# A change to a kernel

A Trainium2 kernel in Tile for eight cores. Each change is traced through the code before it is run; then its result is given, and at the end why.

## The inputs

From the reference program:

~~~python
kernel_name = 'mk_cond_seq_d2_seqx_r4_ef5251'
~~~

The reference program's inputs, by name, type and shape, before any split over the cores:

~~~text
x: bfloat16 [64, 64, 256]
cond_1024: bfloat16 [64, 256]
L0_cond_W_qkv: bfloat16 [256, 768]
L0_cond_b_qkv: bfloat16 [768]
L0_cond_W_proj: bfloat16 [256, 256]
L0_cond_b_proj: bfloat16 [256]
L0_cond_W_fc1: bfloat16 [256, 1024]
L0_cond_b_fc1: bfloat16 [1024]
L0_cond_W_fc2: bfloat16 [1024, 256]
L0_cond_b_fc2: bfloat16 [256]
L0_cond_W_ada: bfloat16 [256, 1536]
L0_cond_b_ada: bfloat16 [1536]
L1_cond_w_proj: bfloat16 [512, 256]
L1_cond_b_proj: bfloat16 [512]
L1_cond_rms_weight: bfloat16 [256]
~~~

## The kernel

This version passes the check below.

~~~python
from contextlib import ExitStack
import concourse.tile as tile
from concourse import mybir
from concourse.replica_groups import get_dma_mask_from_physical, logical_to_physical_core_id
BF = mybir.dt.bfloat16
F32 = mybir.dt.float32
U32 = mybir.dt.uint32
ALU = mybir.AluOpType
ACT = mybir.ActivationFunctionType
AX = mybir.AxisListType
NT = 4
MAGIC = 12582912.0
SLOTS = {"s": 4, "A0": 1, "A1": 1, "B": 1}
WARM = 4200
CHOICE = {}
BONUS = {}
COLS = dict(zT=256, kP=512, qP=512, vP=1024, A=1024, B=512, pn=128, sel=512, av=544, oP=256, pr=512, z2T=256, f1=1536,
            f2=1024, growP=1024, b1P=1024, pbP=512, wqP=512, embP=1024)
FILL = {"kP", "qP", "vP", "A", "B", "pr", "f1", "f2"}
def plan(ops):
    by = {o["name"]: o for o in ops}
    users = {o["name"]: [] for o in ops}
    for o in ops:
        for d in o["deps"]:
            users[d].append(o["name"])
    tail = {}
    def rank(n):
        if n not in tail:
            tail[n] = by[n]["dur"] + BONUS.get(n, 0) + max([rank(u) + 150 for u in users[n]], default=by[n]["after"])
        return tail[n]
    for o in ops:
        rank(o["name"])
    end, free, mode, seq, cols = {}, {}, {}, [], []
    held = {k: [] for k in SLOTS}
    left = [o["name"] for o in ops]
    while left:
        cand = []
        for n in left:
            o = by[n]
            if any(d not in end for d in o["deps"]):
                continue
            t = max([free.get(o["eng"], 0), o["at"]])
            for d in o["deps"]:
                e = by[d]["eng"]
                t = max(t, end[d] + (0 if e == o["eng"] == "PE" else 200 if e == "PE" else 140))
            ok = True
            for tag in o["takes"]:
                h = held[tag]
                if len(h) < SLOTS[tag]:
                    continue
                outs = [max(end[r] for r in rel) + 150 for rel in h if all(r in end for r in rel)]
                if not outs:
                    ok = False
                    break
                t = max(t, min(outs))
            if ok:
                cand.append((t, n))
        t0 = min(c[0] for c in cand)
        eng = by[min(cand)[1]]["eng"]
        t, n = max(((t, n) for t, n in cand if by[n]["eng"] == eng and t <= t0 + 80), key=lambda c: (tail[c[1]], -c[0]))
        o = by[n]
        dur = o["dur"]
        fill = 0
        if o["eng"] == "PE":
            slot = free.get("PE", 0)
            for tag in o["takes"]:
                h = held[tag]
                if len(h) >= SLOTS[tag]:
                    slot = max(slot, min(max(end[r] for r in rel) + 150 for rel in h if all(r in end for r in rel)))
            if o["takes"] and o["fill"]:
                seen = sum(c for e, c in cols if e > t - 3400)
                fill = int(max(0, min((t - slot - 60) // 256, (WARM - seen + 511) // 512)))
            cols.append((t + dur, o["cols"] + 512 * fill))
        if o["eng"] == "PE" and mode.get("PE") != o["mode"]:
            dur += 108
            mode["PE"] = o["mode"]
        for tag in o["takes"]:
            h = held[tag]
            if len(h) >= SLOTS[tag]:
                done = [(max(end[r] for r in rel), i) for i, rel in enumerate(h) if all(r in end for r in rel)]
                h.pop(min(done)[1])
            h.append(o["rel"])
        end[n] = t + dur
        free[o["eng"]] = t + dur
        seq.append((fill, n))
        left.remove(n)
    return seq
def input_shard_spec():
    dp = ("core_a", "core_b", "hbm")
    return {"x": (dp, None, None), "cond_1024": (dp, None)}
def kernel(tc: tile.TileContext, ins: dict, outs: list) -> None:
    nc = tc.nc
    V, S, T, G = nc.vector, nc.scalar, nc.tensor, nc.gpsimd
    out = outs[0]
    ET = mybir.EngineType
    with tc.sbuf_pool(name="const", bufs=1) as cp, tc.psum_pool(name="ps", bufs=4) as pp, tc.psum_pool(
        name="psl", bufs=1
    ) as pl:
        def ps(shape, dt=F32):
            return pp.tile(shape, dt, name="s")
        def sb(shape, dt, name):
            return cp.tile(shape, dt, name=name)
        every = [sb([128, 8, 256], BF, f"every{t}") for t in range(NT)]
        with tc.manual_schedule(engines={ET.PE, ET.Activation, ET.DVE, ET.Pool, ET.SP}), ExitStack() as stack:
            ident = sb([128, 128], BF, "ident")
            V.memset(ident[:], 1.0)
            busy = sb([128, 512], BF, "busy")
            V.memset(busy[:].bitcast(U32), 0)
            b1 = sb([128, 1024], BF, "b1")
            V.memset(b1[:].bitcast(U32), 0)
            c_sb = sb([8, 256], BF, "c_sb")
            nc.sync.dma_start(out=c_sb[:], in_=ins["cond_1024"][:, :])
            w_ada = sb([128, 2, 1536], BF, "w_ada")
            ada_in = ins["L0_cond_W_ada"][:, :].rearrange("(k p) f -> p k f", p=128)
            nc.sync.dma_start(out=w_ada[:, :, 0:512], in_=ada_in[:, :, 0:512])
            x_sb = sb([128, NT, 256], BF, "x_sb")
            xin = ins["x"][:, :, :].rearrange("(t b) n f -> (b n) t f", b=2)
            nc.sync.dma_start(out=x_sb[:, 0:2, :], in_=xin[:, 0:2, :])
            def load_w(name, cols, kt):
                w = sb([128, kt, cols], BF, "w_" + name)
                nc.sync.dma_start(out=w[:], in_=ins[name][:, :].rearrange("(k p) f -> p k f", p=128))
                return w
            def load_row(name, n, eng=nc.sync):
                r = sb([1, n], BF, "r_" + name)
                eng.dma_start(out=r[:], in_=ins[name][:].unsqueeze(0))
                return r
            r_ada = load_row("L0_cond_b_ada", 1536, nc.scalar)
            r_qkv = load_row("L0_cond_b_qkv", 768, nc.scalar)
            w_qkv = load_w("L0_cond_W_qkv", 768, 2)
            nc.sync.dma_start(out=x_sb[:, 2:4, :], in_=xin[:, 2:4, :])
            nc.sync.dma_start(out=w_ada[:, :, 512:1536], in_=ada_in[:, :, 512:1536])
            w_pr = load_w("L0_cond_W_proj", 256, 2)
            bp8 = sb([8, 256], BF, "bp8")
            nc.sync.dma_start(out=bp8[:], in_=ins["L0_cond_b_proj"][:].partition_broadcast(8))
            nc.sync.dma_start(out=b1[32:33, :], in_=ins["L0_cond_b_fc1"][:].unsqueeze(0))
            w_l1 = load_w("L1_cond_w_proj", 256, 4)
            w_f1 = load_w("L0_cond_W_fc1", 1024, 2)
            b28 = sb([8, 256], BF, "b28")
            nc.sync.dma_start(out=b28[:], in_=ins["L0_cond_b_fc2"][:].partition_broadcast(8))
            bl1 = sb([8, 512], BF, "bl1")
            nc.sync.dma_start(out=bl1[:], in_=ins["L1_cond_b_proj"][:].partition_broadcast(8))
            rms8 = sb([8, 256], BF, "rms8")
            nc.sync.dma_start(out=rms8[:], in_=ins["L1_cond_rms_weight"][:].partition_broadcast(8))
            w_f2 = load_w("L0_cond_W_fc2", 256, 8)
            G.affine_select(
                out=ident[:], in_=ident[:], pattern=[[-1, 128]], base=0, channel_multiplier=1,
                compare_op=ALU.is_equal, fill=0.0,
            )
            warm = ps([128, 512])
            for _ in range(8):
                T.matmul(warm[:], busy[:, 0:128], busy[:], start=True, stop=True)
            ones = sb([1, 8], BF, "ones")
            V.memset(ones[:], 1.0)
            twos = sb([1, 8], BF, "twos")
            V.memset(twos[:], 2.0)
            mhalf = sb([128, 4], F32, "mhalf")
            V.memset(mhalf[:], -0.5)
            ones32 = sb([128, 128], F32, "ones32")
            V.memset(ones32[:], 1.0)
            nm = [sb([128, 128], BF, f"nm{t}") for t in range(NT)]
            for n in nm:
                V.memset(n[:].bitcast(U32), 0)
            sel = sb([128, 8, 64], BF, "sel")
            vbf = sb([128, NT * 544], BF, "vbk")
            vbk = vbf[:].rearrange("p (t b j a d) -> p t b j a d", t=NT, b=2, j=8, a=2, d=17)
            V.memset(vbf[:].bitcast(U32), 0)
            for r in range(2):
                rr = slice(64 * r, 64 * r + 64)
                G.tensor_copy(sel[rr, :, :], ident[rr, 64 * r : 64 * r + 8].unsqueeze(2).to_broadcast([64, 8, 64]))
            G.memset(sel[32:33, :, :], 1.0)
            for par in range(2):
                G.memset(vbk[64 * par : 64 * par + 64, :, :, :, par, 16:17].rearrange("p t b j o -> p (t b j) o"), 1.0)
            ops = []
            D = {}
            def E_(name, default):
                return {"DVE": V, "POOL": G, "ACT": S}[CHOICE[name]] if name in CHOICE else default
            def copy(name, default, dst, src):
                e = E_(name, default)
                (e.copy if e is S else e.tensor_copy)(dst, src)
            def op(name, eng, dur, deps, fn, takes=(), rel=(), at=0, mode="128", after=0, alt=None):
                if name in CHOICE:
                    eng, dur = CHOICE[name], alt[CHOICE[name]]
                ops.append(
                    dict(name=name, eng=eng, dur=dur, alt=alt, deps=list(deps), fn=fn, takes=list(takes), rel=list(rel), at=at,
                         mode=mode, after=after, cols=COLS.get(name.rstrip("0123"), 0),
                         fill=name.rstrip("0123") in FILL)
                )
            def fill(p):
                for _ in range(D["fill"]):
                    T.matmul(p, busy[:, 0:128], busy[:, 0 : p.free_size()], start=True, stop=True)
            def bias_T(p, row, two, ms):
                for i, m in enumerate(ms):
                    T.matmul(
                        p[:, i, :], row[:, 128 * m : 128 * m + 128], two[:], start=(i == 0), stop=False,
                        skip_group_check=True,
                    )
            def main_T(p, w, rhs, ms):
                for i, m in enumerate(ms):
                    for k in range(2):
                        T.matmul(
                            p[:, i, :], w[:, k, 128 * m : 128 * m + 128], rhs[:, k, :], start=False, stop=(k == 1),
                            skip_group_check=True,
                        )
            def tr256(name, src):
                def fn():
                    D[name] = ps([128, 2, 128], BF)
                    for k in range(2):
                        T.transpose(D[name][:, k, :], src[:, 128 * k : 128 * k + 128], ident[:])
                return fn
            def tr8(name, src):
                def fn():
                    D[name] = ps([128, 2, 8], BF)
                    for k in range(2):
                        T.transpose(D[name][:, k, :], src[:, 128 * k : 128 * k + 128], ident[0:8, 0:8])
                return fn
            mask = sb([128, 4], F32, "mask")
            op("mask", "DVE", 202, [], lambda: V.tensor_reduce(
                mask[:], ident[:].rearrange("p (r v i) -> p v r i", r=2, v=4), axis=AX.XY, op=ALU.add), at=3300)
            th = sb([8, 256], F32, "th")
            op("tanh", "ACT", 307, [], lambda: S.activation(th[:], c_sb[:], ACT.Tanh, scale=0.5), at=3080)
            sil = sb([8, 256], BF, "sil")
            op("sil", "DVE", 335, ["tanh"], lambda: V.scalar_tensor_tensor(
                sil[:], th[:], 1.0, c_sb[:], op0=ALU.add, op1=ALU.mult))
            silT = sb([128, 2, 8], BF, "silT")
            op("silP", "PE", 60, ["sil"], tr8("silP", sil), ["s"], ["silT"], mode="8", at=4338)
            op("silT", "ACT", 64, ["silP"], lambda: S.copy(silT[:], D["silP"][:]))
            def ada(name, ms):
                def fn():
                    D[name] = ps([128, 4, 8])
                    bias_T(D[name], r_ada, twos, ms)
                    main_T(D[name], w_ada, silT, ms)
                return fn
            def idle(n):
                def fn():
                    p = ps([128, 512])
                    for _ in range(n):
                        T.matmul(p[:], busy[:, 0:128], busy[:], start=True, stop=True)
                return fn
            op("idle", "PE", 860, ["ada1"], idle(4), ["s"], ["idle"])
            s1p = sb([128, 2, 8], F32, "s1p")
            sh1 = sb([128, 2, 8], BF, "sh1")
            op("ada1", "PE", 330, ["silT"], ada("ada1", [2, 3, 0, 1]), ["s"], ["s1p", "sh1"], at=4900)
            op("s1p", "DVE", 81, ["ada1"], lambda: V.tensor_scalar(
                s1p[:], D["ada1"][:, 0:2, :], 0.5, 1.0, op0=ALU.mult, op1=ALU.add))
            op("sh1", "DVE", 81, ["ada1"], lambda: V.tensor_scalar(
                sh1[:], D["ada1"][:, 2:4, :], 0.5, None, op0=ALU.mult))
            s2p = sb([128, 2, 8], F32, "s2p")
            sh2 = sb([128, 2, 8], BF, "sh2")
            op("ada2", "PE", 476, ["silT"], ada("ada2", [8, 9, 6, 7]), ["s"], ["s2p", "sh2"], at=8500)
            op("s2p", "DVE", 81, ["ada2"], lambda: V.tensor_scalar(
                s2p[:], D["ada2"][:, 0:2, :], 0.5, 1.0, op0=ALU.mult, op1=ALU.add))
            op("sh2", "DVE", 81, ["ada2"], lambda: V.tensor_scalar(
                sh2[:], D["ada2"][:, 2:4, :], 0.5, None, op0=ALU.mult))
            def qvb():
                D["qvb"] = ps([128, 4, 8])
                bias_T(D["qvb"], r_qkv, ones, [0, 1, 4, 5])
                main_T(D["qvb"], w_qkv, sh1, [0, 1, 4, 5])
            qb = sb([128, 2, 8], F32, "qb")
            vb = sb([128, 2, 8], BF, "vb")
            op("qvb", "PE", 430, ["sh1"], qvb, ["s"], ["qb", "vb"], at=6300)
            op("qb", "DVE", 81, ["qvb"], lambda: V.tensor_copy(qb[:], D["qvb"][:, 0:2, :]))
            op("vb", "DVE", 81, ["qvb"], lambda: V.tensor_copy(vb[:], D["qvb"][:, 2:4, :]))
            grow = sb([8, 4, 256], BF, "grow")
            gate = sb([128, NT, 4, 256], BF, "gate")
            ab = sb([128, NT, 2, 256], BF, "ab")
            def growP():
                p = D["growP"] = ps([8, 2, 256])
                cs = [512, 1280]
                for i, c0 in enumerate(cs):
                    T.matmul(
                        p[:, i, :], twos[:], r_ada[:, c0 : c0 + 256], start=(i == 0), stop=False, skip_group_check=True
                    )
                for i, c0 in enumerate(cs):
                    for k in range(2):
                        T.matmul(
                            p[:, i, :], silT[:, k, :], w_ada[:, k, c0 : c0 + 256], start=False, stop=(k == 1),
                            skip_group_check=True,
                        )
            def token_rows(dst, rows, i):
                def fn():
                    t, b = i // 2, i % 2
                    row = rows[i : i + 1, :, :].rearrange("p g f -> p (g f)")
                    nc.sync.dma_start(
                        out=dst[64 * b : 64 * b + 64, t, :, :].rearrange("p g f -> p (g f)"),
                        in_=row.unsqueeze(1).to_broadcast([1, 64, row.shape[-1]]),
                    )
                return fn
            op("growP", "PE", 1000, ["silT"], growP, ["s"], ["grow"], at=8500)
            op("grow", "ACT", 478, ["growP"], lambda: S.activation(grow[:, 0:2, :], D["growP"][:], ACT.Copy, scale=0.5))
            def pbP():
                p = D["pbP"] = ps([8, 256])
                for k in range(2):
                    T.matmul(p[:], vb[:, k, :], w_pr[:, k, :], start=(k == 0), stop=(k == 1))
            pb = sb([8, 256], BF, "pb")
            op("pbP", "PE", 260, ["vb"], pbP, ["s"], ["pb"], at=10000)
            op("pb", "DVE", 331, ["pbP"], lambda: V.tensor_tensor(pb[:], D["pbP"][:], bp8[:], op=ALU.add))
            op("gb1", "POOL", 625, ["pb", "grow"], lambda: G.tensor_tensor(
                grow[:, 2, :], pb[:], grow[:, 0, :], op=ALU.mult))
            op("gb2", "POOL", 625, ["grow"], lambda: G.tensor_tensor(
                grow[:, 3, :], b28[:], grow[:, 1, :], op=ALU.mult), at=11800)
            for i in range(8):
                op(f"gate{i}", "SP", 555, ["gb1", "gb2"], token_rows(gate, grow, i))
                op(f"gateok{i}", f"dma{i}", 2200, [f"gate{i}"], lambda: None)
            for h in range(2):
                def b1P(h=h):
                    f = slice(512 * h, 512 * h + 512)
                    p = D[f"b1P{h}"] = ps([8, 512])
                    for k in range(2):
                        T.matmul(p[:], sh2[:, k, :], w_f1[:, k, f], start=(k == 0), stop=(k == 1))
                op(f"b1P{h}", "PE", 500, ["sh2"], b1P, ["s"], [f"b1{h}"], at=11600)
                op(f"b1{h}", "ACT", 478, [f"b1P{h}"], lambda h=h: copy(
                    f"b1{h}", S, b1[0:8, 512 * h : 512 * h + 512], D[f"b1P{h}"][:]), alt={"DVE": 600})
            wabs = sb([128, 1], F32, "wabs")
            wjunk = sb([128, 1024], BF, "wjunk")
            wflat = w_l1[:].rearrange("p m k -> p (m k)")
            op("wabs", "ACT", 1040, [], lambda: S.activation(wjunk[:], wflat, ACT.Abs, accum_out=wabs[:]), at=9800)
            def wsumP():
                D["wsum"] = ps([128, 1])
                T.matmul(D["wsum"][:], ones32[:], wabs[:], start=True, stop=True)
            wmean = sb([128, 1], F32, "wmean")
            wsc = sb([128, 1], F32, "wsc")
            op("wsum", "PE", 110, ["wabs"], wsumP, ["s"], ["wmean"], mode="f")
            op("wmean", "DVE", 65, ["wsum"], lambda: V.tensor_scalar(
                wmean[:], D["wsum"][:], 1.0 / 131072.0, 1e-5, op0=ALU.mult, op1=ALU.max))
            op("wsc", "DVE", 75, ["wmean"], lambda: V.reciprocal(wsc[:], wmean[:]))
            wr = sb([128, 1024], F32, "wr")
            wi = sb([128, 1024], BF, "wi")
            wq = sb([128, 4, 256], BF, "wq")
            wqf = wq[:].rearrange("p m k -> p (m k)")
            op("wr", "POOL", 1085, ["wsc"], lambda: G.tensor_scalar(wr[:], wflat, wsc[:], MAGIC, op0=ALU.mult, op1=ALU.add))
            op("wi", "POOL", 1085, ["wr"], lambda: G.tensor_scalar(wi[:], wr[:], 1.0, -MAGIC, op0=ALU.mult, op1=ALU.add))
            op("wq", "DVE", 330, ["wi"], lambda: V.tensor_scalar(wqf, wi[:], 1.0, -1.0, op0=ALU.min, op1=ALU.max))
            cmx = sb([8, 1], F32, "cmx")
            cinv = sb([8, 1], F32, "cinv")
            csc = sb([8, 1], F32, "csc")
            fac = sb([8, 1], F32, "fac")
            op("cmx", "DVE", 335, [], lambda: V.tensor_reduce(
                cmx[:], c_sb[:], axis=AX.X, op=ALU.max, apply_absolute_value=True), at=3200)
            op("cinv", "DVE", 69, ["cmx"], lambda: V.tensor_scalar(
                cinv[:], cmx[:], 1e-5, 1.0 / 127.0, op0=ALU.max, op1=ALU.mult))
            op("csc", "DVE", 75, ["cinv"], lambda: V.reciprocal(csc[:], cinv[:]))
            op("fac", "DVE", 69, ["cinv", "wmean"], lambda: V.tensor_tensor(fac[:], cinv[:], wmean[0:8, :], op=ALU.mult))
            cr = sb([8, 256], F32, "cr")
            ci = sb([8, 256], BF, "ci")
            cq = sb([8, 256], BF, "cq")
            op("cr", "POOL", 445, ["csc"], lambda: G.tensor_scalar(cr[:], c_sb[:], csc[:], MAGIC, op0=ALU.mult, op1=ALU.add))
            op("ci", "POOL", 445, ["cr"], lambda: G.tensor_scalar(ci[:], cr[:], 1.0, -MAGIC, op0=ALU.mult, op1=ALU.add))
            op("cq", "DVE", 140, ["ci"], lambda: V.tensor_scalar(cq[:], ci[:], 127.0, -128.0, op0=ALU.min, op1=ALU.max))
            wqT = sb([128, 2, 512], BF, "wqT")
            for k in range(2):
                def wqP(k=k):
                    p = D[f"wqP{k}"] = ps([128, 512], BF)
                    for m in range(4):
                        T.transpose(p[:, 128 * m : 128 * m + 128], wq[:, m, 128 * k : 128 * k + 128], ident[:])
                op(f"wqP{k}", "PE", 260, ["wq"], wqP, ["s"], [f"wqT{k}"])
                op(f"wqT{k}", "ACT", 478, [f"wqP{k}"], lambda k=k: copy(
                    f"wqT{k}", S, wqT[:, k, :], D[f"wqP{k}"][:]), alt={"DVE": 532})
            cqT = sb([128, 2, 8], BF, "cqT")
            op("cqP", "PE", 60, ["cq"], tr8("cqP", cq), ["s"], ["cqT"], mode="8")
            op("cqT", "DVE", 73, ["cqP"], lambda: V.tensor_copy(cqT[:], D["cqP"][:]))
            def embP():
                p = D["embP"] = ps([8, 512])
                for k in range(2):
                    T.matmul(p[:], cqT[:, k, :], wqT[:, k, :], start=(k == 0), stop=(k == 1))
            embs = sb([8, 256], F32, "embs")
            embt = sb([8, 256], F32, "embt")
            arow = sb([8, 2, 256], BF, "arow")
            op("bl1p", "POOL", 445, [], lambda: G.tensor_scalar(
                embt[:], bl1[:, 0:256], 1.0, 1.0, op0=ALU.mult, op1=ALU.add), at=15000)
            op("embP", "PE", 480, ["cqT", "wqT0", "wqT1"], embP, ["s"], ["emb0", "emb1"])
            op("emb0", "DVE", 335, ["embP", "fac", "bl1p"], lambda: V.scalar_tensor_tensor(
                embs[:], D["embP"][:, 0:256], fac[:], embt[:], op0=ALU.mult, op1=ALU.add))
            op("emb1", "DVE", 335, ["embP", "fac"], lambda: V.scalar_tensor_tensor(
                arow[:, 1, :], D["embP"][:, 256:512], fac[:], bl1[:, 256:512], op0=ALU.mult, op1=ALU.add))
            op("arow", "POOL", 625, ["emb0"], lambda: G.tensor_tensor(arow[:, 0, :], embs[:], rms8[:], op=ALU.mult))
            for i in range(8):
                op(f"ab{i}", "SP", 555, ["arow", "emb1"], token_rows(ab, arow, i))
                op(f"abok{i}", f"dma{i}", 2000, [f"ab{i}"], lambda: None)
            mv1 = sb([128, NT, 2], F32, "mv1")
            nmr = sb([128, NT], F32, "nmr")
            ve1 = sb([128, NT], F32, "ve1")
            rs1 = sb([128, NT], F32, "rs1")
            of = out[:, :, :].rearrange("(r t b) n f -> t (b n) r f", r=8, b=2)
            def tile_ops(t):
                def N(n):
                    return f"{n}{t}"
                def O(name, eng, dur, deps, fn, takes=(), rel=(), at=0, mode="128", after=0, alt=None):
                    op(N(name), eng, dur, [N(d[1:]) if d[0] == "." else d for d in deps], fn, takes,
                       [N(r) for r in rel], at, mode, after, alt)
                b2n = dict(b=2)
                xt = x_sb[:, t, :]
                st1 = sb([128, 6], F32, N("st1"))
                O("bn1", "DVE", 335, [], lambda: V.bn_stats(st1[:], xt), at=4100 if t < 2 else 6900)
                O("ag1", "DVE", 75, [".bn1"], lambda: V.bn_aggr(mv1[:, t, :], st1[:]))
                O("ve1", "DVE", 70, [".ag1"], lambda: V.tensor_scalar(
                    ve1[:, t : t + 1], mv1[:, t, 1:2], 1e-6, None, op0=ALU.add))
                O("pw1", "POOL", 505, [".ve1"], lambda: G.tensor_tensor(
                    rs1[:, t : t + 1], ve1[:, t : t + 1], mhalf[:, 0:1], op=ALU.pow))
                z = sb([128, 256], BF, N("z"))
                if t < 2:
                    O("z", "DVE", 256, [".pw1"], lambda: V.tensor_scalar(
                        z[:], xt, mv1[:, t, 0:1], rs1[:, t : t + 1], op0=ALU.subtract, op1=ALU.mult))
                else:
                    O("nmr", "DVE", 70, [".pw1"], lambda: V.scalar_tensor_tensor(
                        nmr[:, t : t + 1], mv1[:, t, 0:1], -1.0, rs1[:, t : t + 1], op0=ALU.mult, op1=ALU.mult))
                    O("z", "POOL", 400, [".nmr"], lambda: G.tensor_scalar(
                        z[:], xt, rs1[:, t : t + 1], nmr[:, t : t + 1], op0=ALU.mult, op1=ALU.add))
                def mod(dst, src, sc):
                    V.tensor_tensor(
                        dst[:].rearrange("p k (b n) -> p k b n", b=2), D[src][:].rearrange("p k (b n) -> p k b n", b=2),
                        sc[:, :, 2 * t : 2 * t + 2].unsqueeze(3).to_broadcast([128, 2, 2, 64]), op=ALU.mult,
                    )
                hT = sb([128, 2, 128], BF, N("hT"))
                O("zT", "PE", 115, [".z"], tr256(N("zT"), z), ["s"], ["hT"])
                O("hT", "DVE", 335, [".zT", "s1p"], lambda: mod(hT, N("zT"), s1p))
                def qk(name, c0):
                    def fn():
                        p = D[name] = ps([128, 2, 128])
                        for m in range(2):
                            for k in range(2):
                                T.matmul(
                                    p[:, m, :], w_qkv[:, k, c0 + 128 * m : c0 + 128 * m + 128], hT[:, k, :],
                                    start=(k == 0), stop=(k == 1),
                                )
                    return fn
                O("kP", "PE", 256, [".hT"], qk(N("kP"), 256), ["s"], ["kv0", "kv1", "kv2", "kv3"], at=6400)
                O("qP", "PE", 256, [".hT"], qk(N("qP"), 0), ["s"], ["qT"], at=6400)
                def vP():
                    p = D[N("vP")] = ps([128, 2, 8, 16])
                    for b in range(2):
                        for k in range(2):
                            for par in range(2):
                                wv = w_qkv[:, k, 512:768].rearrange("p (j a d) -> p j a d", a=2, d=16)[:, :, par, :]
                                T.matmul(
                                    p[64 * par : 64 * par + 64, b, :, :], hT[:, k, 64 * b : 64 * b + 64], wv,
                                    start=(k == 0), stop=(k == 1),
                                )
                O("vP", "PE", 330, [".hT"], vP, ["s"], ["vb0", "vb1"], mode="m64", at=6400)
                qT = sb([128, 2, 128], BF, N("qT"))
                kv = sb([128, 2, 2, 4, 64], BF, N("kv"))
                O("qT", "DVE", 335, [".qP", "qb"], lambda: V.tensor_tensor(
                    qT[:].rearrange("p m (b n) -> p m b n", b=2), D[N("qP")][:].rearrange("p m (b n) -> p m b n", b=2),
                    qb[:, :, 2 * t : 2 * t + 2].unsqueeze(3).to_broadcast([128, 2, 2, 64]), op=ALU.add))
                for v in range(4):
                    O(f"kv{v}_" if False else f"kv{v}", "ACT", 358, [".kP", "mask"], lambda v=v: S.activation(
                        kv[:, :, :, v, :].rearrange("p m b n -> p (m b) n"),
                        D[N("kP")][:].rearrange("p m (b n) -> p (m b) n", n=64), ACT.Copy, scale=mask[:, v : v + 1]))
                for par in range(2):
                    pr = slice(64 * par, 64 * par + 64)
                    O(f"vb{par}", "ACT", 264, [".vP"], lambda par=par, pr=pr: copy(
                        N(f"vb{par}"), S, vbk[pr, t, :, :, par, 0:16], D[N("vP")][pr, :, :, :]), alt={"DVE": 335})
                def AP():
                    A = D[N("A")] = [pl.tile([128, 512], F32, name=f"A{r}") for r in range(2)]
                    for mt in range(2):
                        for r in range(2):
                            for b in range(2):
                                rr = slice(64 * r, 64 * r + 64)
                                tb = slice(64 * b, 64 * b + 64)
                                T.matmul(
                                    A[r][tb, 256 * mt : 256 * mt + 256], qT[rr, mt, tb],
                                    kv[rr, mt, b, :, :].rearrange("p v n -> p (v n)"),
                                    start=(mt == 0), stop=(mt == 1), skip_group_check=True,
                                )
                def BP():
                    B = D[N("B")] = pl.tile([128, 2, 4, 128], F32, name="B")
                    for mt in range(2):
                        for vp in range(2):
                            for b in range(2):
                                for r in range(2):
                                    rr = slice(64 * r, 64 * r + 64)
                                    tb = slice(64 * b, 64 * b + 64)
                                    T.matmul(
                                        B[:, r, 2 * mt + vp, tb],
                                        kv[rr, mt, b, 2 * vp : 2 * vp + 2, :].rearrange("p v n -> p (v n)"),
                                        qT[rr, mt, tb],
                                        start=(mt + vp + b == 0), stop=False, skip_group_check=True,
                                    )
                def mx(r):
                    with nc.allow_low_precision("the row maximum rounded to bf16"):
                        V.tensor_reduce(
                            nm[t][:, 64 * r : 64 * r + 8], D[N("A")][r][:].rearrange("p (h m) -> p h m", m=64),
                            axis=AX.X, op=ALU.max, negate=True,
                        )
                kvs = [".qT", ".kv0", ".kv1", ".kv2", ".kv3"]
                O("A", "PE", 260, kvs, AP, ["A0", "A1"], ["mx0", "mx1"], mode="64")
                O("B", "PE", 290, kvs, BP, ["B"], ["exp"], mode="r64")
                O("mx0", "DVE", 598, [".A"], lambda: mx(0))
                O("mx1", "DVE", 598, [".A"], lambda: mx(1))
                def pnP():
                    p = D[N("pn")] = ps([128, 128], BF)
                    T.transpose(p[:], nm[t][:], ident[:])
                nmT = sb([128, 128], BF, N("nmT"))
                O("pn", "PE", 64, [".mx0", ".mx1"], pnP, ["s"], ["nmT"])
                O("nmT", "DVE", 131, [".pn"], lambda: copy(N("nmT"), V, nmT[:], D[N("pn")][:]), alt={"ACT": 170})
                def selP():
                    for c in range(4):
                        for r in range(2):
                            rr = slice(64 * r, 64 * r + 64)
                            T.matmul(
                                D[N("B")][:, r, c, :], sel[rr, 2 * c : 2 * c + 2, :].rearrange("p v n -> p (v n)"),
                                nmT[rr, :], start=False, stop=(c == 3), skip_group_check=True,
                            )
                E = sb([128, 8, 128], BF, N("E"))
                O("sel", "PE", 265, [".nmT", ".B"], selP, mode="r64")
                O("exp", "ACT", 904, [".sel"], lambda: S.activation(
                    E[:].rearrange("p c n -> p (c n)"), D[N("B")][:].rearrange("p r c n -> p (r c n)"),
                    ACT.Exp, scale=0.25))
                def avP():
                    po = D[N("po")] = ps([128, 8, 2, 17])
                    for j in range(8):
                        mt, r, vp = j // 4, (j // 2) % 2, j % 2
                        c = 4 * r + 2 * mt + vp
                        for b in range(2):
                            tb = slice(64 * b, 64 * b + 64)
                            T.matmul(po[tb, j, :, :], E[:, c, tb], vbk[:, t, b, j, :, :], start=True, stop=True)
                rec = sb([128, 8, 2], F32, N("rec"))
                o = sb([128, 256], BF, N("o"))
                oT = sb([128, 2, 128], BF, N("oT"))
                O("av", "PE", 260, [".exp", ".vb0", ".vb1"], avP, ["s"], ["rec", "o"], mode="m64")
                O("rec", "DVE", 165, [".av"], lambda: V.reciprocal(rec[:], D[N("po")][:, :, :, 16]))
                O("o", "DVE", 335, [".rec"], lambda: V.tensor_tensor(
                    o[:].rearrange("p (j a d) -> p j a d", a=2, d=16), D[N("po")][:, :, :, 0:16],
                    rec[:].unsqueeze(3).to_broadcast([128, 8, 2, 16]), op=ALU.mult))
                O("oP", "PE", 115, [".o"], tr256(N("oP"), o), ["s"], ["oT"])
                O("oT", "ACT", 264, [".oP"], lambda: copy(N("oT"), S, oT[:], D[N("oP")][:]), alt={"DVE": 265})
                tok = sel[:, 2 * t : 2 * t + 2, :].rearrange("p b n -> p (b n)")
                def prP():
                    p = D[N("pr")] = ps([128, 256])
                    for k in range(2):
                        T.matmul(p[:], oT[:, k, :], w_pr[:, k, :], start=(k == 0), stop=(k == 1))
                gp = sb([128, 256], BF, N("gp"))
                x2 = sb([128, 256], BF, N("x2"))
                O("pr", "PE", 264, [".oT"], prP, ["s"], ["gp"])
                gates = [f"gateok{2 * t}", f"gateok{2 * t + 1}"]
                O("gp", "DVE", 335, [".pr"] + gates, lambda: V.tensor_tensor(
                    gp[:], D[N("pr")][:], gate[:, t, 0, :], op=ALU.mult))
                xg = sb([128, 256], BF, N("xg"))
                xh = sb([128, 256], BF, N("xh"))
                O("xg", "POOL", 623, gates, lambda: G.tensor_tensor(xg[:], xt, gate[:, t, 2, :], op=ALU.add))
                O("xh", "POOL", 623, [".x2"], lambda: E_(N("xh"), G).tensor_tensor(
                    xh[:], x2[:], gate[:, t, 3, :], op=ALU.add), alt={"DVE": 202})
                O("x2", "DVE", 202, [".gp", ".xg"], lambda: E_(N("x2"), V).tensor_tensor(
                    x2[:], gp[:], xg[:], op=ALU.add), alt={"POOL": 623})
                st2 = sb([128, 6], F32, N("st2"))
                mv = sb([128, 2], F32, N("mv"))
                ve = sb([128, 2], F32, N("ve"))
                z2 = sb([128, 256], BF, N("z2"))
                O("bn", "DVE", 335, [".x2"], lambda: V.bn_stats(st2[:], x2[:]))
                O("ag", "DVE", 75, [".bn"], lambda: V.bn_aggr(mv[:], st2[:]))
                O("ve", "DVE", 70, [".ag"], lambda: V.tensor_scalar(ve[:, 0:1], mv[:, 1:2], 1e-6, None, op0=ALU.add))
                O("pw", "POOL", 505, [".ve"], lambda: G.tensor_tensor(ve[:, 1:2], ve[:, 0:1], mhalf[:, 0:1], op=ALU.pow))
                O("z2", "DVE", 256, [".pw"], lambda: V.tensor_scalar(
                    z2[:], x2[:], mv[:, 0:1], ve[:, 1:2], op0=ALU.subtract, op1=ALU.mult))
                h2 = sb([128, 2, 128], BF, N("h2"))
                O("z2T", "PE", 115, [".z2"], tr256(N("z2T"), z2), ["s"], ["h2"])
                O("h2", "DVE", 335, [".z2T", "s2p"], lambda: mod(h2, N("z2T"), s2p))
                g = sb([128, 8, 128], BF, N("g"))
                for h in range(2):
                    def f1(h=h):
                        p = D[N(f"f1{h}")] = pl.tile([128, 4, 128], F32, name=f"A{h}")
                        for m in range(4 * h, 4 * h + 4):
                            f = slice(128 * m, 128 * m + 128)
                            T.matmul(p[:, m % 4, :], b1[:, f], tok, start=True, stop=False)
                            for k in range(2):
                                T.matmul(p[:, m % 4, :], w_f1[:, k, f], h2[:, k, :], start=False, stop=(k == 1))
                    O(f"f1{h}", "PE", 770, [".h2", "b10", "b11"], f1, [f"A{h}"], [f"g{h}"])
                    O(f"g{h}", "ACT", 478, [f".f1{h}", "table"], lambda h=h: S.activation(
                        g[:, 4 * h : 4 * h + 4, :], D[N(f"f1{h}")][:], ACT.Gelu_apprx_tanh))
                def f2(h):
                    def fn():
                        if h == 0:
                            D[N("f2")] = ps([128, 256])
                        for m in range(4 * h, 4 * h + 4):
                            T.matmul(D[N("f2")][:], g[:, m, :], w_f2[:, m, :], start=(m == 0), stop=(m == 7))
                    return fn
                gp2 = sb([128, 256], BF, N("gp2"))
                x3 = sb([128, 256], BF, N("x3"))
                xa = sb([128, 256], BF, N("xa"))
                sq = sb([128, 256], BF, N("sq"))
                ms = sb([128, 3], F32, N("ms"))
                mine = sb([128, 256], BF, N("mine"))
                O("f20", "PE", 526, [".g0"], f2(0), ["s"], ["gp2"])
                O("f21", "PE", 526, [".g1", ".f20"], f2(1))
                O("gp2", "DVE", 335, [".f21"], lambda: V.tensor_tensor(gp2[:], D[N("f2")][:], gate[:, t, 1, :], op=ALU.mult))
                O("x3", "DVE", 202, [".gp2", ".xh"], lambda: V.tensor_tensor(x3[:], gp2[:], xh[:], op=ALU.add))
                O("sq", "ACT", 400, [".x3"], lambda: S.activation(
                    sq[:], x3[:], ACT.Square, scale=1.0 / 16.0, accum_out=ms[:, 0:1]))
                abk = [f"abok{2 * t}", f"abok{2 * t + 1}"]
                O("xa", "DVE", 202, [".x3"] + abk, lambda: E_(N("xa"), V).tensor_tensor(
                    xa[:], x3[:], ab[:, t, 0, :], op=ALU.mult), alt={"POOL": 623})
                O("ms", "DVE", 70, [".sq"], lambda: V.tensor_scalar(ms[:, 1:2], ms[:, 0:1], 1e-6, None, op0=ALU.add))
                O("pw2", "POOL", 505, [".ms"], lambda: G.tensor_tensor(ms[:, 2:3], ms[:, 1:2], mhalf[:, 0:1], op=ALU.pow))
                O("mine", "DVE", 396, [".pw2", ".xa"], lambda: V.scalar_tensor_tensor(
                    mine[:], xa[:], ms[:, 2:3], ab[:, t, 1, :], op0=ALU.mult, op1=ALU.add))
                def send():
                    cc = D["cc"]
                    for arm in tc.SwitchCoreId([ET.Pool], n=128):
                        rank = arm.logical % 8
                        me = int(arm) % 128
                        root = logical_to_physical_core_id(arm.logical - rank)
                        mask = get_dma_mask_from_physical(me, root)
                        cc.remote_dma(
                            every[t][:, rank, :], mine[:], remote_sem=cc.sems[t], pid=root % 8,
                            routing_id=arm.pa.rid, dma_engine_mask=mask,
                        )
                        if rank == 0:
                            total = sum(
                                get_dma_mask_from_physical(logical_to_physical_core_id(arm.logical + r), root).bit_count()
                                for r in range(8)
                            )
                            cc.wait_inc(cc.sems[t], total, acquire=[every[t][:]])
                    nc.sync.dma_start(out=of[t], in_=every[t][:])
                O("send", "POOL", 50, [".mine", "enter"], send)
                O("snd", "DMAQ", 300, [".send"], lambda: None)
                O("arr", f"arr{t}", 1500, [".snd"], lambda: None)
                O("out", "DMAQ", 1456, [".arr"], lambda: None, after=2800 + 3000 * (NT - 1 - t))
            for t in range(NT):
                for h in range(2):
                    op(f"zero{2 * t + h}", "POOL", 470, [], lambda t=t, h=h: G.memset(
                        every[t][:, 4 * h : 4 * h + 4, :].rearrange("p r f -> p (r f)").bitcast(U32), 0), at=10500)
            def enter():
                D["cc"] = stack.enter_context(
                    tc.collective(replica_groups=[list(range(8))], shared_outs=[e[:] for e in every], sems=NT)
                )
            op("enter", "POOL", 100, [f"zero{i}" for i in range(2 * NT)], enter)
            for t in range(NT):
                tile_ops(t)
            op("table", "ACT", 1283, [f"exp{t}" for t in range(NT)], lambda: None)
            fns = {o["name"]: o["fn"] for o in ops}
            for nfill, n in plan(ops):
                D["fill"] = nfill
                fns[n]()
~~~

## The check

Each version is built for the chip and then run in the instruction-level simulator with its race detector on. The run must end, and the outputs must be finite and agree with the reference within bounds. A version can fail by a data race, a semaphore race, a deadlock, NaN or inf, wrong values, a read of memory that it has not written, or a refusal by the build. The simulator fills memory that was never written with NaN and refuses most reads of bytes that still belong to an earlier tile. Tile gives a tile its slot at its first write; tiles of one tag take their slots in the order in which the code first writes them, while other ready work may be reordered; a deadlock over slots is found when the kernel is built.

## Change 1, to the kernel above

~~~diff
--- before.py
+++ after.py
@@ -547,8 +547,8 @@
                 z2 = sb([128, 256], BF, N("z2"))
                 O("bn", "DVE", 335, [".x2"], lambda: V.bn_stats(st2[:], x2[:]))
                 O("ag", "DVE", 75, [".bn"], lambda: V.bn_aggr(mv[:], st2[:]))
-                O("ve", "DVE", 70, [".ag"], lambda: V.tensor_scalar(ve[:, 0:1], mv[:, 1:2], 1e-6, None, op0=ALU.add))
-                O("pw", "POOL", 505, [".ve"], lambda: G.tensor_tensor(ve[:, 1:2], ve[:, 0:1], mhalf[:, 0:1], op=ALU.pow))
+                O("pw", "POOL", 505, [".ag"], lambda: G.scalar_tensor_tensor(
+                    ve[:, 1:2], mv[:, 1:2], 1e-6, mhalf[:, 0:1], op0=ALU.add, op1=ALU.pow))
                 O("z2", "DVE", 256, [".pw"], lambda: V.tensor_scalar(
                     z2[:], x2[:], mv[:, 0:1], ve[:, 1:2], op0=ALU.subtract, op1=ALU.mult))
                 h2 = sb([128, 2, 128], BF, N("h2"))
~~~

### Trace

1. The diff has one hunk, inside `tile_ops`.
   - It removes op `ve`, the DVE `V.tensor_scalar` that wrote `ve[:, 0:1]` from `mv[:, 1:2]`.
   - It rewrites op `pw`: still POOL, 505, now with deps `[".ag"]`. `G.scalar_tensor_tensor` reads `mv[:, 1:2]`, the immediate 1e-6 and `mhalf[:, 0:1]`, and writes `ve[:, 1:2]`.
   - Shapes are [128, 1] F32 in SBUF. No PSUM bank, pool tag, tile or written semaphore is touched.

2. Names. Does any remaining op depend on `ve0` to `ve3`? The deps on this chain are `.bn` for `ag`, `.ag` for `pw` and `.pw` for `z2`. `O("pw1", "POOL", 505, [".ve1"]` names a different op, and `pw2` names `.ms`. For t=0, `N("ve1")` is `ve10`, while the removed name was `ve0`, so nothing collides. `users[d].append` finds every key, so `plan` meets no missing name.

3. Writers before reads. `V.bn_aggr(mv[:], st2[:])` writes both columns of `mv`. `pw` reads column 1, and `z2` reads `mv[:, 0:1]` and `ve[:, 1:2]`. Is the now unwritten `ve[:, 0:1]` read anywhere? Its only reader was the old `pw`. `mhalf` is filled by `V.memset(mhalf[:], -0.5)` before any op. No unwritten read arises.

4. Arithmetic. The form used by `emb0`, `D["embP"][:, 0:256], fac[:], embt[:], op0=ALU.mult, op1=ALU.add`, gives (in0 op0 scalar) op1 in1. Here that is (var + 1e-6) ** -0.5, the same quantity as before. With variance 0.25 it gives about 2.0, and a constant row gives 1000, which is finite. The operand order is not reversed. Values stand if the instruction runs.

5. Cross-engine order. `mv` goes from DVE to Pool and `ve` from Pool to DVE. Both are tile accesses, which Tile tracks and covers with semaphores. The former chain crossed the same two engines at the same places. `mhalf` is a constant written once. Each Q7 core handles its own 16 partitions, and the operands keep partition p on partition p, so the Trainium skill's GPSIMD warning about reading another core's partitions has no case here. No race appears.

6. Schedule. Removing a 70 ns DVE op for t=0..3 changes the ranks in `plan`, so the emitted order may shift. An op is emitted only after its deps, by `if any(d not in end for d in o["deps"])`. A full tag admits a new tile only when all the `rel` names of one of its holders are in `end`. `s` is full at four holders, and `A0`, `A1` and `B` at one each. Any order produced therefore emits the releases of these four tags ahead of their reuse. `fill` may differ in count, but it writes into the fresh tile before that op's own `start=True` matmuls. No cycle over these tags follows.

7. Operand rules. Pool may not touch PSUM, and all three tensors are SBUF. All start on partition 0, F32 at 4-byte offsets: `mv[:, 1:2]` at byte 4 and `ve[:, 1:2]` at byte 4. Memory legality closes.

8. Instruction legality on the engine. Is `scalar_tensor_tensor` an instruction Pool takes? The uses in the code are `sil`, `emb0`, `emb1`, `nmr` and `mine`, all on `V`. The Pool calls are `tensor_tensor`, `tensor_scalar`, `tensor_copy`, `memset` and `affine_select`. `pw1` and `pw2` issue `G.tensor_tensor(..., op=ALU.pow)` against an `mhalf` tensor, with the epsilon added by a separate DVE op. For tiles 2 and 3, `nmr` needs the three-operand form and runs on DVE, though its input comes from Pool and its consumer `z` is on Pool.
   The Trainium skill's GPSIMD page describes `tensor_tensor`, `tensor_copy`, `memset` and `iota`, dispatched through a function table by opcode. It does not say that a `scalar_tensor_tensor` entry exists. The vector page names `scalar_tensor_tensor` only in a check of Vector instructions. No printed line establishes legality, so this stays open and is the single exposed point.

9. Weighing. Names, data, order, slots and arithmetic close in steps 2 to 6. The riskiest new access is the Pool three-operand instruction that combines add and pow, an opcode and engine pairing nothing printed demonstrates. If Pool lacks it, the refusal comes at build for tile 0's `pw0`, before any simulation, on every schedule. If Pool has it, nothing else stands in the way of a pass. The forecast leans to a build refusal, with a real chance of passing.

Verdict before the run: the build refuses it (chance of passing: 40 in 100).

### Result

The version was refused by the build.

~~~text
ValueError: I-736: Engine Pool is invalid for TensorScalarPtr instruction. Must be DVE. A scalar_tensor_tensor runs only on the Vector engine (DVE), and the compiler refuses the program. Use nc.vector.scalar_tensor_tensor
~~~

## Why change 1 failed

Another version passed the same check. Against the failing version (the hunks that bear on the fault; 6 others are left out):

~~~diff
--- before.py
+++ after.py
@@ -547,8 +563,8 @@
                 z2 = sb([128, 256], BF, N("z2"))
                 O("bn", "DVE", 335, [".x2"], lambda: V.bn_stats(st2[:], x2[:]))
                 O("ag", "DVE", 75, [".bn"], lambda: V.bn_aggr(mv[:], st2[:]))
-                O("pw", "POOL", 505, [".ag"], lambda: G.scalar_tensor_tensor(
-                    ve[:, 1:2], mv[:, 1:2], 1e-6, mhalf[:, 0:1], op0=ALU.add, op1=ALU.pow))
+                O("ve", "DVE", 70, [".ag"], lambda: V.tensor_scalar(ve[:, 0:1], mv[:, 1:2], 1e-6, None, op0=ALU.add))
+                O("pw", "POOL", 505, [".ve"], lambda: G.tensor_tensor(ve[:, 1:2], ve[:, 0:1], mhalf[:, 0:1], op=ALU.pow))
                 O("z2", "DVE", 256, [".pw"], lambda: V.tensor_scalar(
                     z2[:], x2[:], mv[:, 0:1], ve[:, 1:2], op0=ALU.subtract, op1=ALU.mult))
                 h2 = sb([128, 2, 128], BF, N("h2"))
~~~

The message names an engine rule: `scalar_tensor_tensor` may be issued only on DVE. The change replaced two legal instructions, `V.tensor_scalar(ve[:, 0:1], mv[:, 1:2], 1e-6, ...)` on DVE and `G.tensor_tensor(..., op=ALU.pow)` on Pool, with one `G.scalar_tensor_tensor(ve[:, 1:2], mv[:, 1:2], 1e-6, mhalf[:, 0:1], op0=ALU.add, op1=ALU.pow)`. `G` is `nc.gpsimd`, so the instruction, which the message calls TensorScalarPtr, goes to engine Pool and the build stops with I-736. Tiles, shapes, dependencies and arithmetic play no part. The message names neither `pw` nor a tile, but this is the only `scalar_tensor_tensor` on `G` in the printed failing version, as `sil`, `emb0`, `emb1`, `nmr` and `mine` all use `V`.

The printed hunk restores `ve` on `V` and a two-input `G.tensor_tensor` with `op=ALU.pow` in `pw`, and makes `pw` wait for `.ve` again. That removes the refused instruction, so it cures the fault rather than silencing a check. The deciding rule comes from the message. The GPSIMD page does not state that this instruction is absent on Pool; it names elementwise `tensor_tensor` and `tensor_copy` there.

On a chip. The build refuses this version, so no program exists and nothing reaches a chip.

The trace in hindsight. The forecast was right. Step 8 decided it: every printed `scalar_tensor_tensor` other than the new one is on `V`, and the Pool calls never use it. It left the question open because no printed rule settled it; the message now does.

Step 6 has one false statement about `fill`: "it writes into the fresh tile before that op's own `start=True` matmuls". `def fill(p)` is defined and `D["fill"] = nfill` is set, but no printed op calls `fill`, so it writes nothing.

Step 9's "for tile 0's `pw0`" is a guess, since `plan` picks the order and the message names no tile. The doubt in steps 8 and 9 whether Pool takes this instruction is settled: it does not.

To carry over. When a change fuses a DVE step and a Pool step into one instruction, check that the chosen engine accepts that instruction at all: `scalar_tensor_tensor` is for DVE only, by the build's message, even where its operands lie in SBUF and the `op=ALU.pow` step alone is accepted on Pool as a `tensor_tensor`.
